# A change to a kernel

A Trainium2 kernel in raw Bass. Each change is traced through the code before it is run; then its result is given, and at the end why.

## The inputs

From the reference program:

~~~python
kernel_name = 'mk_adj_resnorm_d2_adj_r2_546a28'
_drawn_inputs = setup_inputs
def setup_inputs(seed: int=0):
    np.random.seed(seed)
    _w = jnp.asarray
    def _rec_inputs():
        import jax
        import jax.numpy as jnp
        _gk = jax.random.key(seed)
        x = -0.0004776 + 1.001 * jax.random.normal(jax.random.fold_in(_gk, 1), (1354, 512), jnp.float32)
        _a = jax.random.bernoulli(jax.random.fold_in(_gk, 2), 0.00295421, (1354, 1354))
        _a = jnp.logical_or(_a, jnp.eye(1354, dtype=bool))
        _af = _a.astype(jnp.float32)
        adj = _af
        return (x, adj)
    x, adj = _rec_inputs()
    def _L0_gnn_setup():
        import jax, jax.numpy as jnp
        import numpy as np
        N, H, E, HEADS = (1500, 512, 10000, 8)
        DK = H // HEADS
        key = jax.random.key(seed)
        k1, k2, k3, k4 = jax.random.split(key, 4)
        inst_feature = jax.random.normal(k1, (N, H), dtype=jnp.float32)
        rel_pair_index = jax.random.randint(k2, (E, 2), 0, N, dtype=jnp.int64)
        agg = jnp.zeros((N, N), dtype=jnp.float32)
        agg = agg.at[rel_pair_index[:, 0], rel_pair_index[:, 1]].set(1.0)
        agg = agg.at[jnp.arange(N), jnp.arange(N)].set(1.0)
        std = float(np.sqrt(2.0 / (H + DK)))
        Wq = jax.random.normal(k3, (H, H), dtype=jnp.float32) * std
        Wk = jax.random.normal(k4, (H, H), dtype=jnp.float32) * std
        bq = jnp.zeros((H,), dtype=jnp.float32)
        bk = jnp.zeros((H,), dtype=jnp.float32)
        return {'inst_feature': inst_feature, 'aggregator_matrix': agg, 'rel_pair_index': rel_pair_index, 'Wq': Wq, 'bq': bq, 'Wk': Wk, 'bk': bk}
    _L0_gnn_all = _L0_gnn_setup()
    _L0_gnn_in = {k: v for k, v in _L0_gnn_all.items() if k in ('rel_pair_index', 'Wq', 'bq', 'Wk', 'bk')}
    del _L0_gnn_all
    def _L1_gnn_setup():
        import jax, jax.numpy as jnp
        import numpy as np
        N = 4096
        IN_FEATURES = 512
        OUT_FEATURES = 512
        key = jax.random.key(seed)
        k_x, k_adj, k_w, k_b = jax.random.split(key, 4)
        x = jax.random.normal(k_x, (N, IN_FEATURES), dtype=jnp.float32)
        adj = jax.random.uniform(k_adj, (N, N), dtype=jnp.float32)
        stdv = 1.0 / np.sqrt(OUT_FEATURES)
        weight = jax.random.uniform(k_w, (IN_FEATURES, OUT_FEATURES), dtype=jnp.float32, minval=-stdv, maxval=stdv)
        bias = jax.random.uniform(k_b, (OUT_FEATURES,), dtype=jnp.float32, minval=-stdv, maxval=stdv)
        return {'x': x, 'adj': adj, 'weight': weight, 'bias': bias}
    _L1_gnn_all = _L1_gnn_setup()
    _L1_gnn_in = {k: v for k, v in _L1_gnn_all.items() if k in ('weight', 'bias')}
    del _L1_gnn_all
    return {'x': x, 'adj': adj, 'L0_gnn_rel_pair_index': _L0_gnn_in['rel_pair_index'], 'L0_gnn_Wq': _L0_gnn_in['Wq'], 'L0_gnn_bq': _L0_gnn_in['bq'], 'L0_gnn_Wk': _L0_gnn_in['Wk'], 'L0_gnn_bk': _L0_gnn_in['bk'], 'L1_gnn_weight': _L1_gnn_in['weight'], 'L1_gnn_bias': _L1_gnn_in['bias']}
def setup_inputs(seed=0):
    import zlib
    import numpy as np
    out = dict(_drawn_inputs(seed))
    spreads = {'L0_gnn_bq': (0.0, 2.0), 'L0_gnn_bk': (0.0, 2.0)}
    factors = {'L0_gnn_Wq': 40.394, 'L0_gnn_Wk': 46.139, 'L1_gnn_bias': 3.95}
    for name, (base, spread) in spreads.items():
        noise = np.random.default_rng([zlib.crc32(name.encode()), seed]).standard_normal(out[name].shape)
        drawn = base * np.exp(spread * noise) if base else spread * noise
        out[name] = jnp.asarray(drawn.astype(out[name].dtype))
    for name, factor in factors.items():
        out[name] = (out[name] * factor).astype(out[name].dtype)
    return out
~~~

## The kernel

This version passes the check below. Parts that the changes do not touch are left out, as marked.

~~~python
import numpy as np
import concourse.bass as bass
from concourse import mybir
from contextlib import ExitStack
N = 1354
H = 512
E = 10000
HEADS = 8
DK = H // HEADS
P = 128
T = (N + P - 1) // P
LAST = N - (T - 1) * P
NP = T * P
KF = H // P
EP = P
EC = -(-E // EP)
SLOTS = 64
TOP = 8
LOOKED = 47
LEFT = EC - LOOKED
EB = 4
WP = P // 2
WORD_ONE = 2.0 ** -6
LOOKS = (LEFT + EB - 1) // EB
HOT_PARTS = 3
FIRST_PARTS = ((0, 3), (3, 6), (6, 9), (9, T))
WORDS_BEFORE = {2: (2,), 3: (3,), 4: (4,), 5: (5, 6), 6: (7, 8), 7: (9, 10)}
CASTS_AFTER = {0: (4,), 1: (5,), 2: (6,), 3: (7, 8), 4: (9,), 5: (10,)}
LOOKS_IN = {8: (0, 1, 2, 3), 9: (4, 5, 6, 7)}
# ... lines 30 to 33 left out
SPANS = [(0, 512), (512, 1024), (1024, N)]
UNITS = KF * len(SPANS)
# ... lines 36 to 43 left out
WS = 256.0
WQS = 16.0
# ... lines 46 to 48 left out
FAR = 4096.0
GONE = -1e30
def resnorm_graph(nc, x, adj, pairs, pairs_left, b_qk, w1, b1, adj_t, adj_cols, wq_t, wk_t, adj_diag, out):
    f32, f16, i32 = mybir.dt.float32, mybir.dt.float16, mybir.dt.int32
# ... lines 53 to 55 left out
    with ExitStack() as ctx:
        def sb(name, shape, dt=f32):
            return ctx.enter_context(nc.sbuf_tensor(name, shape, dt))
        def sem(name):
# ... lines 60 to 76 left out
        wT = sb("wT", [P, 2, KF, H])
# ... lines 78 to 87 left out
        stackL = sb("stackL", [P, NP], f16)
# ... lines 89 to 94 left out
        ident = sb("ident", [P, P])
        ones = sb("ones", [P, P])
        ones16 = sb("ones16", [P, P], f16)
# ... lines 98 to 100 left out
        earlier = sb("earlier", [P, SLOTS])
        col_no = sb("col_no", [P, NP], f16)
# ... lines 103 to 127 left out
        wqk_hi = [a[:, 0:KF * H].rearrange("p (k o) -> p k o", k=KF)
                  for a in (cols[:, :].bitcast(f16), y[:, :, :].rearrange("p a h -> p (a h)").bitcast(f16))]
        wqk_lo = [hot[:, n * KF * H:(n + 1) * KF * H].rearrange("p (k o) -> p k o", k=KF) for n in range(2)]
        top_key = sb("top_key", [P, 2 * TOP])
        top_i = sb("top_i", [P, 4, TOP], i32)
        found = sb("found", [P, TOP])
        top3 = sb("top3", [P, TOP, 3], f16)
        flag = sb("flag", [P, TOP], f16)
        many = sb("many", [P, 1])
        some = sb("some", [P, 1])
        many16 = sb("many16", [P, 1], f16)
        seen = sb("seen", [P, TOP])
        total = sb("total", [P, 1])
        pos = sb("pos", [P, 3, TOP])
        pos16 = sb("pos16", [P, TOP], f16)
        pos_all = ed_cand[0:EP]
        slot = sb("slot", [P, 16])
# ... lines 145 to 148 left out
        def take(n):
            nonlocal at
            at += n
# ... lines 152 to 157 stand in the diff
        xsT, xoT = (a.bitcast(f16).rearrange("p (a n) -> p a n", a=2) for a in (xsT, xoT))
        qk = take(KF * P).rearrange("p (k two g) -> p k two g", k=KF, two=2)
        score = take(HEADS * EXTRA).rearrange("p (h g) -> p h g", h=HEADS)
        assert at <= 3 * KF * H
        bias_row = raw[0:1, 3 * KF * H - 2 * H:3 * KF * H - H]
        bias_hl = raw[0:1, 3 * KF * H - H:3 * KF * H].bitcast(f16).rearrange("p (a h) -> p a h", a=2)
        dT = onehot[:, 0:2 * KF * SLOTS].rearrange("p (a n) -> p a n", a=2)
        mix = xs[:, :, :, :].rearrange("p a t h -> p (a t h)").rearrange("p (a k i) -> p a k i", a=2, k=KF)
        d_adj, d_live, d_mask, d_score = (raw[:, n * N:(n + 1) * N] for n in range(4))
        d_x = raw[:, 4 * N:4 * N + H]
        d_prob, d_share = flat_stage[:, 0:N], flat_stage[:, N:2 * N]
        d_shareT = flat_stage[:, 2 * N:2 * N + NP].rearrange("p (k i) -> p k i", k=T)
# ... lines 170 to 173 left out
        d_no = sb("d_no", [P, 1])
        d_st = sb("d_st", [P, 12])
        d_s = sb("d_s", [P, 24])
        tr = [ctx.enter_context(nc.psum_tensor(f"tr{i}", [P, 512], f32)) for i in range(3)]
        tr16 = [b[:, :].bitcast(f16) for b in tr]
        acc = [ctx.enter_context(nc.psum_tensor(f"acc{i}", [P, 512], f32)) for i in range(5)]
        WORD, PRE, TOT, MANY, CMP = 0, EC, EC + TOP, EC + 2 * TOP, EC + 2 * TOP + 4
        edges_loaded, left_loaded, w1_loaded, wq_loaded, wk_loaded, bias_loaded = map(sem, ("edges_loaded", "left_loaded", "w1_loaded", "wq_loaded", "wk_loaded", "bias_loaded"))
        x_loaded = [sem(f"x_loaded{i}") for i in range(4)]
        adj_loaded = [sem(f"adj_loaded{i}") for i in range(RING)]
        diag_loaded, counts_stored, idx_ready, edges_looked_up = map(sem, ("diag_loaded", "counts_stored", "idx_ready", "edges_looked_up"))
        row_stored, col_stored, row_spread, col_spread = map(sem, ("row_stored", "col_stored", "row_spread", "col_spread"))
        y_stored = [sem(f"y_stored{i}") for i in range(YS)]
        pad_zeroed, consts, slot_consts, late_consts, bit_eye_ready = map(sem, ("pad_zeroed", "consts", "slot_consts", "late_consts", "bit_eye_ready"))
        dve_step, pool_step, edges_split = map(sem, ("dve_step", "pool_step", "edges_split"))
        x_hi, x_lo, w1_hi, w1_lo = map(sem, ("x_hi", "x_lo", "w1_hi", "w1_lo"))
        first_cast, adj_cast, words_done, words_folded, table_ready = map(sem, ("first_cast", "adj_cast", "words_done", "words_folded", "table_ready"))
        first_loaded = [sem(f"first_loaded{i}") for i in range(len(FIRST_PARTS))]
        hot_ready, looked, picked, selected = map(sem, ("hot_ready", "looked", "picked", "selected"))
        sums_done, coefs_ready = map(sem, ("sums_done", "coefs_ready"))
# ... lines 194 to 200 stand in the diff
        xsub_T, xobj_T, xsT_ready, xoT_ready, q_done, k_done = map(sem, ("xsub_T", "xobj_T", "xsT_ready", "xoT_ready", "q_done", "k_done"))
        xsT_hi, xoT_hi, wqk_hi_ready, wqk_lo_ready = map(sem, ("xsT_hi", "xoT_hi", "wqk_hi_ready", "wqk_lo_ready"))
        cols_in, cols_laid, scores_ready, scores_spread = map(sem, ("cols_in", "cols_laid", "scores_ready", "scores_spread"))
        live_done, exps_in, exps_done, shares_ready, mixed = map(sem, ("live_done", "exps_in", "exps_done", "shares_ready", "mixed"))
        qk_read, change_ready, change_T, dT_hi, dT_lo = map(sem, ("qk_read", "change_ready", "change_T", "dT_hi", "dT_lo"))
        dS_done, right_hi, right_lo, low_ready = map(sem, ("dS_done", "right_hi", "right_lo", "low_ready"))
        bias_row_loaded, bias_split, biased, ones_laid, out_done, z_ready, z_moments, z_root = map(sem, ("bias_row_loaded", "bias_split", "biased", "ones_laid", "out_done", "z_ready", "z_moments", "z_root"))
        z_stats, z_normed, z_half_normed = map(sem, ("z_stats", "z_normed", "z_half_normed"))
        map_clear, map_idx_ready, map_zeroed, map_marked = map(sem, ("map_clear", "map_idx_ready", "map_zeroed", "map_marked"))
        general_in, rows_in, general_step, early_read = map(sem, ("general_in", "rows_in", "general_step", "early_read"))
        turn = sem("turn")
        out_stored = [sem(f"out_stored{i}") for i in range(4)]
        last_stored = [sem(f"last_stored{i}") for i in range(2)]
# ... lines 214 to 227 left out
        def overflow(eng):
            eng.wait_ge(count_ready, 1)
            return eng.If(eng.value_load(count_i[0:1, 0:1], min_val=0, max_val=E) > SLOTS)
        def general_sp(sp):
# ... lines 232 to 238 left out
            sp.wait_ge(map_marked, 16 * EC)
# ... lines 240 to 244 left out
        def general_pool(pool):
            pool.wait_ge(map_idx_ready, 1)
            pool.wait_ge(map_zeroed, 16 * T)
            for c in range(EC):
                nc.gpsimd.indirect_dma_start(
                    out=live_flat, out_offset=bass.IndirectOffsetOnAxis(ap=ed_idx[0:EP, c:c + 1], axis=0),
                    in_=ones[0:EP, 0:1], in_offset=None, bounds_check=N * N - 1, oob_is_err=False).then_inc(map_marked, 16)
                pool.wait_ge(map_marked, 16 * (c + 1))
            pool.wait_ge(turn, FINISHED)
        def general_pe(pe):
            mm = nc.tensor.matmul
# ... lines 256 to 304 left out
        def general_act(act):
# ... lines 306 to 314 left out
            with act.Fori(0, T) as t:
# ... lines 316 to 332 left out
                A.activation(d_st[:, 10:11], d_st[:, 7:8], ACT.Sqrt, bias=eps[:]).then_inc(turn, 1)
                act.wait_ge(turn, at + TAIL + 7)
                A.activation(d_x1, d_y, ACT.Identity, bias=d_st[:, 9:10], scale=d_st[:, 8:9]).then_inc(turn, 1)
            act.wait_ge(turn, FINISHED)
        def general_dve(dve):
# ... lines 338 to 341 left out
            def step(ins):
                nonlocal k
                k += 1
                ins.then_inc(general_step, 1)
                dve.wait_ge(general_step, base + k)
# ... lines 347 to 421 left out
            V.memset(mix[:, :, :, N:NP], 0.0).then_inc(turn, 1)
            with dve.Fori(0, KF) as f:
# ... lines 424 to 427 left out
                for b, (i, j) in enumerate(SPANS):
# ... lines 429 to 431 left out
                    last = V.scalar_tensor_tensor(low, acc[b][:, 0:j - i], 1.0 / XS, high, ALU.mult, ALU.subtract)
# ... lines 433 to 447 left out
        def _(sp):
# ... lines 449 to 457 left out
            sp.dma_start(x_sb[64:LAST, T - 1, :], x[(T - 1) * P + 64:N, :]).then_inc(x_loaded[3], 16)
# ... lines 459 to 479 left out
            sp.dma_start(bias_row[:, :], b1.rearrange("(o h) -> o h", o=1)).then_inc(bias_row_loaded, 16)
# ... lines 481 to 483 left out
            sp.dma_start(wT[:, 0], wq_t.rearrange("(k p) o -> p k o", p=P)).then_inc(wq_loaded, 16)
            sp.dma_start(wT[:, 1], wk_t.rearrange("(k p) o -> p k o", p=P)).then_inc(wk_loaded, 16)
            sp.wait_ge(bias_split, 2)
            sp.dma_start(stackR[BIAS_ROW:BIAS_ROW + 1, :, :], bias_hl[:, :, :]).then_inc(biased, 16)
# ... lines 488 to 500 left out
        def _(pool):
# ... lines 502 to 504 left out
            nc.gpsimd.memset(ones16[:], 1.0).then_inc(pool_step, 1)
            nc.gpsimd.memset(ones[:], 1.0).then_inc(pool_step, 1)
            nc.gpsimd.memset(ident[:], 0.0).then_inc(pool_step, 1)
# ... lines 508 to 516 left out
            nc.gpsimd.affine_select(out=ident[:], in_=ident[:], compare_op=ALU.not_equal, fill=1.0,
                                    base=0, pattern=[[-1, P]], channel_multiplier=1).then_inc(slot_consts, 1)
            nc.gpsimd.affine_select(out=below16[:], in_=ones16[:], compare_op=ALU.is_gt, fill=0.0,
# ... lines 520 to 522 left out
            nc.gpsimd.memset(earlier[:], 1.0).then_inc(late_consts, 1)
            for half in range(2):
                pool.wait_ge(late_consts, 1 + half)
                part = earlier[64 * half:64 * half + 64, :]
                nc.gpsimd.affine_select(out=part, in_=part, compare_op=ALU.is_gt, fill=0.0,
                                        base=0, pattern=[[-1, SLOTS]], channel_multiplier=1).then_inc(late_consts, 1)
            pool.wait_ge(late_consts, 3)
            nc.gpsimd.iota(col_no[:], pattern=[[1, NP]], base=0, channel_multiplier=0,
                           allow_small_or_imprecise_dtypes=True).then_inc(late_consts, 1)
            pool.wait_ge(idx_ready, 1)
            for c in range(LOOKED):
                nc.gpsimd.indirect_dma_start(
                    out=ed_adj[0:EP, c:c + 1], out_offset=None, in_=adj_flat,
                    in_offset=bass.IndirectOffsetOnAxis(ap=ed_idx[0:EP, c:c + 1], axis=0)).then_inc(edges_looked_up, 16)
            pool.wait_ge(top_ready, 1)
            for c in range(TOP):
# ... lines 539 to 547 stand in the diff
                in_offset=bass.IndirectOffsetOnAxis(ap=slot_i[:, 1:2], axis=0)).then_inc(xobj_in, 16)
            nc.gpsimd.indirect_dma_start(
                out=xsub, out_offset=None, in_=x,
# ... lines 551 to 561 left out
            pool.wait_ge(ones_laid, 1)
            for rows_in in (cols_in, xsub_in, xobj_in, gsub_in):
                pool.wait_ge(rows_in, 16)
            nc.gpsimd.tensor_copy(stackL[0:BIAS_ROW, 0:N], col_rows).then_inc(cols_laid, 1)
# ... lines 566 to 569 left out
        def _(act):
# ... lines 571 to 579 left out
            def root(s, floor):
                return nc.scalar.activation(s[:, 10:11], s[:, 7:8], ACT.Sqrt, bias=floor)
            def high_x(g):
                act.wait_ge(x_loaded[g], 16 if g < 3 else 48)
                for t in range(*FIRST_PARTS[g]):
                    nc.scalar.mul(xs[:, 0, t, :], x_sb[:, t, :], XS).then_inc(x_hi, 1)
# ... lines 586 to 590 left out
            for k in range(T):
                nc.scalar.mul(bit_eye[:, k, 0:WP], fold_eye[:], WORD_ONE * 2 ** k).then_inc(bit_eye_ready, 1)
# ... lines 593 to 597 left out
            for i in range(T):
                act.wait_ge(moments_ready, i + 1)
                act.wait_ge(coefs_ready, i + 1)
                root(st[:, i % 2], eps_row[:, i:i + 1]).then_inc(root_ready, 1)
                act.dma_start(sums_dram[i * P:(i + 1) * P, 0:H], y4(i)).then_inc(y_stored[i % YS], 16)
                for t in CASTS_AFTER.get(i, ()):
# ... lines 604 to 609 stand in the diff
                act.wait_ge(x1_ready, i + 1)
                nc.scalar.mul(x1s[:, 0, i, :], x_sb[:, i, :], XS).then_inc(x1_hi, 1)
            def mix_high(u):
# ... lines 613 to 621 stand in the diff
            nc.scalar.mul(wqk_hi[1], wT[:, 1], WQS).then_inc(wqk_hi_ready, 1)
            act.wait_ge(bias_row_loaded, 16)
            nc.scalar.mul(bias_hl[:, 0], bias_row[:, :], WS).then_inc(bias_split, 1)
            for u in range(3):
# ... lines 626 to 633 stand in the diff
            nc.scalar.mul(xsT[:, 0], tr[1][:, 0:KF * SLOTS], XS).then_inc(xsT_hi, 1)
            act.wait_ge(k_done, 1)
            act.wait_ge(bias_loaded, 16)
            for k in range(KF):
                last = nc.scalar.activation(kT_slots[:, k * SLOTS:(k + 1) * SLOTS], tr[2][:, k * SLOTS:(k + 1) * SLOTS],
# ... lines 639 to 663 stand in the diff
            for t in range(T):
                act.wait_ge(z_moments, t + 1)
                root(st[:, t % 2], eps[:]).then_inc(z_root, 1)
                act.wait_ge(z_stats, t + 1)
                part = y4(t) if t < T - 1 else y4(t)[:, 0:HALF]
                nc.scalar.activation(part, part, ACT.Identity, bias=st[:, t % 2, 9:10],
                                     scale=st[:, t % 2, 8:9]).then_inc(z_normed, 1)
# ... lines 671 to 674 left out
        def _(dve):
            steps = 0
            def step(ins):
                nonlocal steps
                steps += 1
                ins.then_inc(dve_step, 1)
                dve.wait_ge(dve_step, steps)
# ... lines 682 to 714 left out
            def split_x(t):
                dve.wait_ge(x_hi, t + 1)
                V.scalar_tensor_tensor(xs[:, 1, t, :], x_sb[:, t, :], XS, xs[:, 0, t, :],
                                       ALU.mult, ALU.subtract).then_inc(x_lo, 1)
# ... lines 719 to 728 left out
            def coefs(ts):
                dve.wait_ge(dve_step, steps)
                col = slice(ts[0], ts[-1] + 1)
                step(V.scalar_tensor_tensor(gain[:, col], counts[:, col, 0], XS, two_c0[:, col], ALU.mult, ALU.add))
                step(V.reciprocal(gain[:, col], gain[:, col]))
                step(V.tensor_tensor(inv[:, col], gain[:, col], neg_c0[:, col], ALU.mult))
                step(V.tensor_scalar(inv[:, col], inv[:, col], 1.0, None, ALU.add))
                V.scalar_tensor_tensor(eps_row[:, col], inv[:, col], EPS, inv[:, col], ALU.mult, ALU.mult).then_inc(coefs_ready, len(ts))
# ... lines 737 to 742 left out
            def hot_part(n):
                a, b = LEFT * EP * n // HOT_PARTS, LEFT * EP * (n + 1) // HOT_PARTS
                dve.wait_ge(row_spread, 16)
                V.tensor_scalar(hot[:, a:b], hot[:, a:b], row_no[:, 0:1], None, ALU.is_equal).then_inc(hot_ready, 1)
            def pick(n):
                dve.wait_ge(looked, n + 1)
                dve.wait_ge(col_spread, 16)
                part, bank = edge_slice(n), tr[n % 2]
                V.scalar_tensor_tensor(hot[:, part], cols[:, part], row_no[:, 0:1], bank[:, 0:part.stop - part.start],
                                       ALU.is_equal, ALU.mult).then_inc(picked, 1)
            def mix_low(u):
                i, j = SPANS[u // KF]
                dve.wait_ge(mix_hi, u + 1)
                V.scalar_tensor_tensor(mix[:, 1, u % KF, i:j], mix_bank(u)[:, 0:j - i], 1.0 / XS, mix[:, 0, u % KF, i:j],
                                       ALU.mult, ALU.subtract).then_inc(mix_lo, 1)
# ... lines 758 to 771 left out
            def add_sums(i):
                dve.wait_ge(sums_done, i + 1)
                dve.wait_ge(coefs_ready, i + 1)
                if i >= YS:
                    dve.wait_ge(x1_ready, i - YS + 1)
                    dve.wait_ge(y_stored[i % YS], 16 * (i // YS))
                V.scalar_tensor_tensor(y4(i), sum_bank(i)[:, :], gain[:, i:i + 1], x_sb[:, i, :],
                                       ALU.mult, ALU.add).then_inc(y_ready, 1)
                dve.wait_ge(y_ready, i + 1)
                if i >= 2:
                    dve.wait_ge(x1_ready, i - 1)
                moments(st[:, i % 2], y4(i)).then_inc(moments_ready, 1)
# ... lines 784 to 786 left out
            def low_x1(i):
                dve.wait_ge(x1_hi, i + 1)
                V.scalar_tensor_tensor(x1s[:, 1, i, :], x_sb[:, i, :], XS, x1s[:, 0, i, :],
                                       ALU.mult, ALU.subtract).then_inc(x1_lo, 1)
# ... lines 791 to 794 left out
            def left_candidates():
# ... lines 796 to 804 left out
                V.tensor_scalar(ti[:, 3], pos[0:EP, 0], -1.0, 0.0, ALU.add, ALU.max).then_inc(top_ready, 1)
            def left_over():
                step(V.scalar_tensor_tensor(ed_junk[0:EP, LOOKED:EC], left_cand, 0.0, ones[0:EP, 0:LEFT], ALU.is_gt, ALU.mult, accum_out=many[0:EP]))
                step(V.tensor_scalar(many[0:EP], many[0:EP], float(TOP), FAR, ALU.is_gt, ALU.mult))
            def top_candidates():
                nonlocal steps
                dve.wait_ge(edges_looked_up, 16 * LOOKED)
                V.scalar_tensor_tensor(cand[:, 0:LOOKED], ed_adj[0:EP], 1.0, ekey[:, 0:LOOKED], ALU.is_equal, ALU.mult).then_inc(dve_step, 1)
                steps += 1
                dve.wait_ge(top_found, 16 * TOP)
                step(V.scalar_tensor_tensor(cand[:, LOOKED:LOOKED + TOP], got, 1.0, left_key, ALU.is_equal, ALU.mult))
                step(V.max(best, cand[:, 0:LOOKED + TOP]))
                V.tensor_scalar(flag[0:EP], best, 0.0, None, ALU.is_gt).then_inc(flags_ready, 1)
# ... lines 818 to 823 left out
                steps += 3
            def many_candidates():
                step(V.scalar_tensor_tensor(ed_junk[0:EP, 0:LOOKED + TOP], cand[:, 0:LOOKED + TOP], 0.0, ones[0:EP, 0:LOOKED + TOP],
# ... lines 827 to 836 stand in the diff
                    dve.wait_ge(dve_step, steps)
                    V.tensor_scalar(fold_in[:, 0, :], folded[:], 2 ** T - 1, None, ALU.bitwise_and).then_inc(dve_step, 1)
                    V.tensor_scalar(fold_in[:, 1, :], folded[:], T, None, ALU.logical_shift_right).then_inc(dve_step, 1)
# ... lines 840 to 873 stand in the diff
            dve.wait_ge(numbered, 1)
            tot = acc[3][:, TOT:TOT + TOP]
            step(V.tensor_tensor_scan(seen[:], ones[:, 0:TOP], tot, 0.0, ALU.mult, ALU.add))
            step(V.tensor_tensor(pos[:, 0], seen[:], tot, ALU.subtract))
            step(V.tensor_tensor(pos[:, 1], pos[:, 0], acc[3][:, PRE:PRE + TOP], ALU.add))
            step(V.tensor_tensor(pos16[0:EP], pos[0:EP, 1], pos[0:EP, 2], ALU.add))
            V.tensor_tensor(onehot[0:EP].rearrange("p (f c) -> p f c", f=P), pos16[0:EP].unsqueeze(1).broadcast_to([EP, P, TOP]),
                            slot_no[0:EP], ALU.is_equal).then_inc(onehot_ready, 1)
            many_candidates()
# ... lines 883 to 907 stand in the diff
            step(V.tensor_tensor_reduce(out=junk, in0=same[:, 0:SLOTS], in1=earlier[:], scale=1.0, scalar=0.0,
                                        op0=ALU.mult, op1=ALU.max, accum_out=dup_row))
            step(V.tensor_tensor_reduce(out=junk, in0=keq, in1=earlier[:], scale=1.0, scalar=0.0,
                                        op0=ALU.mult, op1=ALU.max, accum_out=dup_key))
# ... lines 912 to 919 stand in the diff
            V.scalar_tensor_tensor(xsT[:, 1], tr[1][:, 0:KF * SLOTS], XS, xsT[:, 0], ALU.mult, ALU.subtract).then_inc(xsT_ready, 1)
            dve.wait_ge(w1_hi, 1)
            V.scalar_tensor_tensor(whl[:, 1], w1_raw, WS, whl[:, 0], ALU.mult, ALU.subtract).then_inc(w1_lo, 1)
# ... lines 923 to 925 left out
            for k in range(KF):
                last = V.scalar_tensor_tensor(qk[:, k], tr[1][:, k * SLOTS:(k + 1) * SLOTS].unsqueeze(1).broadcast_to([P, 2, SLOTS]),
                                              bias_q[:, k:k + 1],
# ... lines 929 to 935 stand in the diff
            dve.wait_ge(dots_done, 1)
            step(V.tensor_scalar(sc, tr[2][:, 0:HEADS], 1.0 / (XS * WQS * np.sqrt(DK)), keep, ALU.mult, ALU.mult))
            step(V.tensor_scalar(sc, sc, gone, None, ALU.add))
            V.tensor_tensor(spread[0:64].rearrange("p (h g) -> p h g", h=HEADS), eye.unsqueeze(1).broadcast_to([64, HEADS, SLOTS]),
                            sc[0:64].unsqueeze(2).broadcast_to([64, HEADS, SLOTS]), ALU.mult).then_inc(scores_ready, 1)
            step(V.tensor_scalar(keq, same[:, 0:SLOTS], -1.0, -GONE, ALU.add, ALU.mult))
# ... lines 942 to 945 left out
            dve.wait_ge(scores_spread, 1)
            step(V.tensor_tensor(score[:, :, 0:SLOTS], tr[1][:, :].rearrange("p (h g) -> p h g", h=HEADS),
                                 keq.unsqueeze(1).broadcast_to([P, HEADS, SLOTS]), ALU.add))
# ... lines 949 to 955 stand in the diff
            plain, off = slot[:, 7:8], slot[:, 9:10]
            step(V.tensor_tensor(off, gsub[:, H:H + 1], aii, ALU.subtract))
            step(V.tensor_tensor(plain, off, tr[2][:, HEADS:HEADS + 1], ALU.subtract))
# ... lines 959 to 980 left out
            step(V.tensor_tensor(vv, cdw[:, 2:3], cdw[:, 0:1], ALU.subtract))
            step(V.tensor_tensor(vv, vv, keep, ALU.mult))
            V.tensor_scalar(vsame[0:64], same[0:64], vv[0:64], None, ALU.mult).then_inc(shares_ready, 1)
            n = small[:, 64:68]
            step(V.tensor_tensor(n[:, 0:1], cdw[:, 0:1], aii, ALU.mult))
            step(V.scalar_tensor_tensor(n[:, 1:2], cdw[:, 1:2], 1.0, n[:, 0:1], ALU.add, ALU.subtract))
            step(V.tensor_scalar(n[:, 2:3], both, cdw[:, 0:1], 1.0 / A0, ALU.mult, ALU.mult))
# ... lines 988 to 998 stand in the diff
            dve.wait_ge(slot_root, 2)
            step(scale_shift(norm_b))
# ... lines 1001 to 1008 stand in the diff
            V.scalar_tensor_tensor(stackR[64:P, 1, :], dx1[64:P, :], WS, stackR[64:P, 0, :], ALU.mult, ALU.subtract).then_inc(right_lo, 1)
# ... lines 1010 to 1015 stand in the diff
            def finish_stats(t):
                dve.wait_ge(z_root, t + 1)
                scale_shift(st[:, t % 2]).then_inc(z_stats, 1)
            for t in range(T - 1):
# ... lines 1020 to 1022 left out
                V.scalar_tensor_tensor(y4(t), out_bank(t)[:, :], 1.0 / WS, x_sb[:, OUT_ORDER[t], :], ALU.mult, ALU.add).then_inc(z_ready, 1)
# ... lines 1024 to 1031 left out
            for n, (a, b) in enumerate(LAST_PARTS):
                part = y4(t)[:, a:b]
                dve.wait_ge(out_done, T + n)
                V.scalar_tensor_tensor(part, last_bank(n)[:, 0:b - a], 1.0 / WS, x_sb[:, OUT_ORDER[t], a:b],
# ... lines 1036 to 1050 left out
        def _(pe):
            mm = nc.tensor.matmul
# ... lines 1053 to 1071 left out
            def look(n):
# ... lines 1073 to 1077 left out
                if n >= 2:
                    pe.wait_ge(picked, n - 1)
                mm(tr[n % 2][:, 0:part.stop - part.start], table[:], hot[:, part], start=True, stop=True).then_inc(looked, 1)
# ... lines 1081 to 1083 left out
            for g, (a, b) in enumerate(FIRST_PARTS):
                ks = range(a, b)
# ... lines 1086 to 1096 left out
            def select(n):
                pe.wait_ge(picked, n + 1)
# ... lines 1099 to 1102 left out
            for i in range(2, T):
# ... lines 1104 to 1107 left out
                looks = LOOKS_IN.get(i, ())
                for n, (a, b) in enumerate(zip(LOOK_AT, LOOK_AT[1:] + (T,))):
                    if looks:
                        look(looks[n])
                    sum_neighbours(i, range(a, b), range(2))
                    if i == T - 1 and n == 0:
                        for c in range(LOOKS):
                            select(c)
            def mix_rows(first, last):
                for u, k in MIX_ORDER[first:last]:
                    i, j = SPANS[u // KF]
                    f = u % KF
                    if k == 0 and 2 <= u < 4:
                        pe.wait_ge(y_ready, T - 3 + u)
                    elif k == 0 and u >= 4:
                        pe.wait_ge(mix_lo, u - 3)
                    if u == 0:
                        pe.wait_ge(x1_lo, k + 1)
                    for half in range(2):
                        ins = mm(mix_bank(u)[:, 0:j - i], x1s[0:width[k], half, k, f * P:(f + 1) * P], adjT[0:width[k], k, i:j],
# ... lines 1128 to 1158 stand in the diff
                    for k in range(KF):
                        for m, (w, a) in enumerate(((hi, 0), (hi, 1), (lo, 0))):
                            last = mm(bank[:, o * SLOTS:(o + 1) * SLOTS], w[:, k, o * P:(o + 1) * P],
# ... lines 1162 to 1189 stand in the diff
                for n, (a, b) in enumerate(((0, 0), (0, 1), (1, 0))):
# ... lines 1191 to 1197 stand in the diff
                    for m, (a, b) in enumerate(((0, 0), (0, 1), (1, 0))):
                        last = mm(bank, mix[:, a, k, t * P:(t + 1) * P], whl[:, b, k, columns], start=(k == 0 and m == 0), stop=False)
                return last
# ... lines 1201 to 1203 left out
            with overflow(pe):
                for n in range(EARLY):
                    mm(out_bank(n)[:, :], ones16[:], whl[:, 0, 0, :], start=False, stop=True)
# ... lines 1207 to 1209 left out
            def correct(bank, n, columns):
# ... lines 1211 to 1217 left out
                for half in range(2):
                    last = mm(bank, stackL[:, t * P:(t + 1) * P], stackR[:, half, columns], start=False, stop=(half == 1))
# ... lines 1220 to 1267 left out
~~~

## The check

Each version is built for the chip and then run in the instruction-level simulator with its race detector on. The run must end, and the outputs must be finite and agree with the reference within bounds. A version can fail by a data race, a semaphore race, a deadlock, NaN or inf, wrong values, a read of memory that it has not written, or a refusal by the build. The simulator fills memory that was never written with NaN and refuses most reads of bytes that still belong to an earlier tile.

## Change 1, to the kernel above

~~~diff
--- before.py
+++ after.py
@@ -152,6 +152,7 @@
             return raw[:, at - n:at]
         EXTRA = SLOTS + 3
         xsub, xobj, spread, same, keq, vsame, small = map(take, (H, H, H, P, SLOTS, P, 80))
+        subs16 = spread.bitcast(f16)
         head_of = take(2)
         gsub, q, kk, dx1 = map(take, (GW, H, H, H))
         xsT, xoT, kT_slots = (take(KF * SLOTS) for _ in range(3))
@@ -194,7 +195,7 @@
         y_ready, stats_ready, x1_ready, x1_hi, x1_lo = map(sem, ("y_ready", "stats_ready", "x1_ready", "x1_hi", "x1_lo"))
         mix_done, mix_hi, mix_lo, keys_ready, dots_done = map(sem, ("mix_done", "mix_hi", "mix_lo", "keys_ready", "dots_done"))
         moments_ready, root_ready, slot_moments, slot_root = map(sem, ("moments_ready", "root_ready", "slot_moments", "slot_root"))
-        top_ready, top_found, flags_ready, numbered, many_ready, onehot_ready, compacted = map(sem, ("top_ready", "top_found", "flags_ready", "numbered", "many_ready", "onehot_ready", "compacted"))
+        top_ready, top_found, flags_ready, numbered, many_ready, many_counted, onehot_ready, compacted = map(sem, ("top_ready", "top_found", "flags_ready", "numbered", "many_ready", "many_counted", "onehot_ready", "compacted"))
         count_ready = sem("count_ready")
         slot_idx_ready, xsub_in, xobj_in, gsub_in = map(sem, ("slot_idx_ready", "xsub_in", "xobj_in", "gsub_in"))
         spread_ready, subs_spread, same_ready = map(sem, ("spread_ready", "subs_spread", "same_ready"))
@@ -539,9 +540,6 @@
                 nc.gpsimd.indirect_dma_start(
                     out=found[0:EP, c:c + 1], out_offset=None, in_=adj_flat,
                     in_offset=bass.IndirectOffsetOnAxis(ap=top_i[0:EP, 3, c:c + 1], axis=0)).then_inc(top_found, 16)
-            pool.wait_ge(edges_looked_up, 16 * LOOKED)
-            pool.wait_ge(top_found, 16 * TOP)
-            nc.gpsimd.memset(stackL[0:64, :], 1.0).then_inc(ones_laid, 1)
             pool.wait_ge(slot_idx_ready, 1)
             nc.gpsimd.indirect_dma_start(
                 out=xobj, out_offset=None, in_=x,
@@ -604,6 +602,10 @@
                     cast_adj(t)
                 if i == T - 1:
                     act.dma_start(sums_dram.rearrange("(t p) c -> p t c", p=P)[:, :, H:GW], counts[:, :, :]).then_inc(counts_stored, 16)
+                if i == T - 2:
+                    act.wait_ge(picked, LOOKS)
+                    act.wait_ge(wq_loaded, 16)
+                    nc.scalar.mul(wqk_hi[0], wT[:, 0], WQS).then_inc(wqk_hi_ready, 1)
                 act.wait_ge(stats_ready, i + 1)
                 nc.scalar.activation(x_sb[:, i, :], y4(i), ACT.Identity, bias=st[:, i % 2, 9:10],
                                      scale=st[:, i % 2, 8:9]).then_inc(x1_ready, 1)
@@ -613,9 +615,6 @@
                 i, j = SPANS[u // KF]
                 act.wait_ge(mix_done, u + 1)
                 nc.scalar.mul(mix[:, 0, u % KF, i:j], mix_bank(u)[:, 0:j - i], 1.0 / XS).then_inc(mix_hi, 1)
-            act.wait_ge(picked, LOOKS)
-            act.wait_ge(wq_loaded, 16)
-            nc.scalar.mul(wqk_hi[0], wT[:, 0], WQS).then_inc(wqk_hi_ready, 1)
             for b in range(2):
                 act.wait_ge(y_stored[b], 16 * len(range(b, T, YS)))
             act.wait_ge(wk_loaded, 16)
@@ -626,8 +625,9 @@
                 mix_high(u)
             act.wait_ge(w1_loaded, 16)
             nc.scalar.mul(whl[:, 0], w1_raw, WS).then_inc(w1_hi, 1)
-            for u in range(3, 5):
-                mix_high(u)
+            act.wait_ge(late_consts, 4)
+            nc.scalar.activation(stackL[0:64, :], col_no[0:64, :], ACT.Identity, bias=ones[0:64, 0:1], scale=0.0).then_inc(ones_laid, 1)
+            mix_high(3)
             act.wait_ge(xobj_T, 1)
             nc.scalar.mul(xoT[:, 0], tr[2][:, 0:KF * SLOTS], XS).then_inc(xoT_hi, 1)
             act.wait_ge(xsub_T, 1)
@@ -639,25 +639,26 @@
                                             ACT.Identity, bias=bias_col[:, 1, k:k + 1], scale=1.0 / (XS * WQS))
             last.then_inc(keys_ready, 1)
             nc.scalar.activation(table_loader[:, 1:2], eps[:], ACT.Exp)
+            mix_high(4)
             mix_high(5)
-            mix_high(6)
             act.wait_ge(exps_in, 1)
             nc.scalar.activation(score, score, ACT.Exp).then_inc(exps_done, 1)
             nc.scalar.activation(table_loader[:, 2:3], eps[:], ACT.Sqrt)
             act.wait_ge(slot_moments, 1)
             root(st[:, 0], eps[:]).then_inc(slot_root, 1)
+            mix_high(6)
             mix_high(7)
-            mix_high(8)
             act.wait_ge(slot_moments, 2)
             root(st[:, 1], eps[:]).then_inc(slot_root, 1)
+            mix_high(8)
             mix_high(9)
-            mix_high(10)
             act.wait_ge(change_T, 1)
             nc.scalar.mul(dT[:, 0, :], tr[0][:, 0:KF * SLOTS], XS).then_inc(dT_hi, 1)
             act.wait_ge(change_ready, 1)
             nc.scalar.mul(stackR[64:P, 0, :], dx1[64:P, :], WS).then_inc(right_hi, 1)
             act.wait_ge(dS_done, 1)
             nc.scalar.mul(stackR[0:BIAS_ROW, 0, :], tr[2][0:BIAS_ROW, :], 1.0 / XS).then_inc(right_hi, 1)
+            mix_high(10)
             mix_high(11)
             with overflow(act):
                 general_act(act)
@@ -827,10 +828,14 @@
                                             ALU.is_gt, ALU.mult, accum_out=some[0:EP]))
                 V.tensor_scalar(many16[0:EP], some[0:EP], many[0:EP], float(TOP), ALU.add, ALU.is_gt).then_inc(many_ready, 1)
             for i in range(T):
-                if i == T - 1:
-                    low_x1(T - 2)
+                looks = LOOKS_IN.get(i + 1, ())
+                for n in looks[:1]:
+                    pick(n)
+                if i == T - 2:
+                    coefs(WORDS_BEFORE[7])
+                add_sums(i)
+                if i == T - 2:
                     left_candidates()
-                add_sums(i)
                 for t in WORDS_BEFORE.get(i + 1, ()):
                     fold(t)
                 if i == 6:
@@ -840,34 +845,37 @@
                     steps += 2
                     dve.wait_ge(dve_step, steps)
                     V.tensor_copy(table[:], fold_in[:, :, :].rearrange("p a w -> p (a w)")).then_inc(table_ready, 1)
-                if i + 1 in WORDS_BEFORE:
+                if i + 1 in WORDS_BEFORE and i != 6:
                     coefs(WORDS_BEFORE[i + 1])
-                looks = LOOKS_IN.get(i + 1, ())
-                for n in looks[:1]:
+                for n in looks[1:2]:
                     pick(n)
+                if i == T - 1:
+                    low_x1(T - 2)
                 scale_shift_of(i)
-                for n in looks[1:2]:
+                for n in looks[2:3]:
                     pick(n)
                 if 1 <= i < T - 1:
                     low_x1(i - 1)
-                for n in looks[2:]:
+                for n in looks[3:]:
                     pick(n)
                 if 4 <= i < 4 + HOT_PARTS:
                     hot_part(i - 4)
+            def low_weights(n, ks):
+                dve.wait_ge(wqk_hi_ready, n + 1)
+                for k in ks:
+                    V.scalar_tensor_tensor(wqk_lo[n][:, k], wT[:, n, k], WQS, wqk_hi[n][:, k], ALU.mult, ALU.subtract).then_inc(wqk_lo_ready, 1)
+            left_over()
+            V.memset(mix[:, :, :, N:NP], 0.0)
+            low_weights(0, range(0, 2))
             low_x1(T - 1)
-            V.memset(mix[:, :, :, N:NP], 0.0)
-            left_over()
-            for n in range(2):
-                dve.wait_ge(wqk_hi_ready, n + 1)
-                V.scalar_tensor_tensor(wqk_lo[n], wT[:, n], WQS, wqk_hi[n], ALU.mult, ALU.subtract).then_inc(wqk_lo_ready, 1)
-                mix_low(n)
+            low_weights(0, range(2, KF))
+            low_weights(1, range(KF))
             dve.wait_ge(slot_consts, 3)
             step(V.tensor_copy(slot_no[:, :, :], slot_of[:, :].unsqueeze(2).broadcast_to([P, P, TOP])))
             dve.wait_ge(bias_loaded, 16)
             step(V.tensor_scalar(bias_q[:, :], bias_col[:, 0, :], XS * WQS, None, ALU.mult))
-            mix_low(2)
-            dve.wait_ge(bias_split, 1)
-            V.scalar_tensor_tensor(bias_hl[:, 1], bias_row[:, :], WS, bias_hl[:, 0], ALU.mult, ALU.subtract).then_inc(bias_split, 1)
+            for u in range(2):
+                mix_low(u)
             top_candidates()
             dve.wait_ge(flags_ready, 1)
             step(V.tensor_scalar(pos[0:EP, 2], flag[0:EP], -FAR, FAR, ALU.mult, ALU.add))
@@ -883,25 +891,25 @@
             dve.wait_ge(compacted, 1)
             step(V.tensor_copy(slot[:, 0:3], acc[3][:, CMP:CMP + 3]))
             V.tensor_copy(slot_i[:], slot[:, 0:2]).then_inc(slot_idx_ready, 1)
+            sub, col, valid = slot[:, 3:4], slot[:, 1:2], slot[:, 2:3]
+            step(V.tensor_scalar(slot[:, 5:6], valid, -1.0, FAR, ALU.add, ALU.mult))
+            step(V.tensor_tensor(sub, slot[:, 0:1], slot[:, 5:6], ALU.add))
+            eye = ident[0:64, 0:64]
+            step(V.tensor_scalar(subs16[0:64, 0:64], eye, sub[0:64], None, ALU.mult))
+            step(V.tensor_scalar(subs16[0:64, 64:128], eye, sub[0:64], None, ALU.mult))
+            V.tensor_scalar(subs16[0:64, 128:192], eye, col[0:64], None, ALU.mult).then_inc(spread_ready, 1)
+            dve.wait_ge(many_counted, 1)
             step(V.scalar_tensor_tensor(total[:], acc[3][:, MANY:MANY + 1], 2.0 * SLOTS, seen[:, TOP - 1:TOP], ALU.mult, ALU.add))
             V.tensor_scalar(count_i[:], total[:], float(E), None, ALU.min).then_inc(count_ready, 1)
             step(V.tensor_scalar(fits, total[:], float(SLOTS), None, ALU.is_le))
-            sub, key, valid = slot[:, 3:4], slot[:, 4:5], slot[:, 2:3]
-            step(V.tensor_scalar(slot[:, 5:6], valid, -1.0, FAR, ALU.add, ALU.mult))
-            step(V.tensor_tensor(sub, slot[:, 0:1], slot[:, 5:6], ALU.add))
-            step(V.scalar_tensor_tensor(key, sub, 2048.0, slot[:, 1:2], ALU.mult, ALU.add))
-            eye = ident[0:64, 0:64]
-            step(V.tensor_scalar(spread[0:64, 0:64], eye, sub[0:64], None, ALU.mult))
-            step(V.tensor_scalar(spread[0:64, 64:128], eye, sub[0:64], None, ALU.mult))
-            V.tensor_scalar(spread[0:64, 128:192], eye, key[0:64], None, ALU.mult).then_inc(spread_ready, 1)
             dve.wait_ge(late_consts, 4)
             V.tensor_scalar(stackL[64:P, :], col_no[64:P, :], sub[64:P], None, ALU.is_equal).then_inc(low_ready, 1)
-            mix_low(3)
+            mix_low(2)
             V.tensor_scalar(head_of[:, 0:1], row_no[:, 0:1], float(DK), None, ALU.is_lt)
             V.tensor_scalar(head_of[:, 1:2], row_no[:, 0:1], float(DK), None, ALU.is_ge)
             dve.wait_ge(subs_spread, 1)
             step(V.tensor_scalar(same, tr[0][:, 0:P], sub, None, ALU.is_equal))
-            V.tensor_scalar(keq, tr[0][:, P:P + SLOTS], key, None, ALU.is_equal).then_inc(same_ready, 1)
+            V.scalar_tensor_tensor(keq, tr[0][:, P:P + SLOTS], col, same[:, 0:SLOTS], ALU.is_equal, ALU.mult).then_inc(same_ready, 1)
             dve.wait_ge(same_ready, 1)
             dup_row, dup_key, rep, keep = small[:, 0:1], small[:, 1:2], small[:, 2:3], small[:, 3:4]
             junk = small[:, 16:80]
@@ -912,8 +920,9 @@
             step(V.scalar_tensor_tensor(rep, dup_row, 0.0, valid, ALU.is_equal, ALU.mult))
             step(V.tensor_tensor(rep, rep, fits, ALU.mult))
             step(V.scalar_tensor_tensor(keep, dup_key, 0.0, valid, ALU.is_equal, ALU.mult))
-            dve.wait_ge(xobj_T, 1)
-            mix_low(4)
+            dve.wait_ge(bias_split, 1)
+            V.scalar_tensor_tensor(bias_hl[:, 1], bias_row[:, :], WS, bias_hl[:, 0], ALU.mult, ALU.subtract).then_inc(bias_split, 1)
+            mix_low(3)
             dve.wait_ge(xoT_hi, 1)
             V.scalar_tensor_tensor(xoT[:, 1], tr[2][:, 0:KF * SLOTS], XS, xoT[:, 0], ALU.mult, ALU.subtract).then_inc(xoT_ready, 1)
             dve.wait_ge(xsT_hi, 1)
@@ -929,7 +938,7 @@
                                               kT_slots[:, k * SLOTS:(k + 1) * SLOTS].unsqueeze(1).broadcast_to([P, 2, SLOTS]),
                                               ALU.add, ALU.mult)
             last.then_inc(qk_read, 1)
-            mix_low(5)
+            mix_low(4)
             sc = small[:, 4:12]
             gone = slot[:, 6:7]
             step(V.tensor_scalar(gone, keep, -1.0, -GONE, ALU.add, ALU.mult))
@@ -949,7 +958,7 @@
             top = small[:, 16:24]
             step(V.reduce_max(top, score[:, :, 0:SLOTS + 2], AX.X))
             V.tensor_tensor(score, score, top.unsqueeze(2).broadcast_to([P, HEADS, EXTRA]), ALU.subtract).then_inc(exps_in, 1)
-            mix_low(6)
+            mix_low(5)
             dve.wait_ge(gsub_in, 16)
             dve.wait_ge(live_done, 1)
             aii = gsub[:, H + 1:H + 2]
@@ -988,11 +997,11 @@
             step(V.tensor_tensor(n[:, 3:4], n[:, 1:2], n[:, 2:3], ALU.subtract))
             step(V.tensor_scalar(q, xsub, n[:, 3:4], None, ALU.mult))
             step(V.scalar_tensor_tensor(q, gsub[:, 0:H], n[:, 2:3], q, ALU.mult, ALU.add))
-            mix_low(7)
+            mix_low(6)
             dve.wait_ge(mixed, 1)
             step(V.tensor_tensor(q, q, tr[2][:, :], ALU.add))
             moments(norm_b, q).then_inc(slot_moments, 1)
-            mix_low(8)
+            mix_low(7)
             dve.wait_ge(slot_root, 1)
             step(scale_shift(norm_a))
             step(V.tensor_scalar(kk, kk, norm_a[:, 8:9], norm_a[:, 9:10], ALU.mult, ALU.add))
@@ -1001,8 +1010,8 @@
             step(V.tensor_scalar(q, q, norm_b[:, 8:9], norm_b[:, 9:10], ALU.mult, ALU.add))
             step(V.tensor_tensor(dx1, q, kk, ALU.subtract))
             V.tensor_scalar(dx1, dx1, rep, None, ALU.mult).then_inc(change_ready, 1)
+            mix_low(8)
             mix_low(9)
-            mix_low(10)
             dve.wait_ge(dT_hi, 1)
             V.scalar_tensor_tensor(dT[:, 1, :], tr[0][:, 0:KF * SLOTS], XS, dT[:, 0, :], ALU.mult, ALU.subtract).then_inc(dT_lo, 1)
             dve.wait_ge(right_hi, 1)
@@ -1010,6 +1019,7 @@
             dve.wait_ge(right_hi, 2)
             V.scalar_tensor_tensor(stackR[0:BIAS_ROW, 1, :], tr[2][0:BIAS_ROW, :], 1.0 / XS, stackR[0:BIAS_ROW, 0, :],
                                    ALU.mult, ALU.subtract).then_inc(right_lo, 1)
+            mix_low(10)
             mix_low(11)
             with overflow(dve):
                 general_dve(dve)
@@ -1128,31 +1138,31 @@
                                  start=(k == 0 and half == 0), stop=(k == T - 1 and half == 1))
                     if k == T - 1:
                         ins.then_inc(mix_done, 1)
-            mix_rows(0, 43)
+            mix_rows(0, 31)
             pe.wait_ge(flags_ready, 1)
             mm(acc[3][:, PRE:PRE + TOP], below16[0:EP, :], flag[0:EP, :], start=True, stop=True)
             mm(acc[3][:, TOT:TOT + TOP], ones16[0:EP, :], flag[0:EP, :], start=True, stop=True).then_inc(numbered, 1)
-            mix_rows(43, 48)
+            mix_rows(31, 37)
             pe.wait_ge(onehot_ready, 1)
-            pe.wait_ge(many_ready, 1)
-            mm(acc[3][:, MANY:MANY + 1], ones16[0:EP, :], many16[0:EP, :], start=True, stop=True)
             for c in range(TOP):
                 last = mm(acc[3][:, CMP:CMP + 3], onehot[0:EP, c:P * TOP:TOP], top3[0:EP, c, :], start=(c == 0), stop=(c == TOP - 1))
             last.then_inc(compacted, 1)
-            mix_rows(48, 54)
+            pe.wait_ge(many_ready, 1)
+            mm(acc[3][:, MANY:MANY + 1], ones16[0:EP, :], many16[0:EP, :], start=True, stop=True).then_inc(many_counted, 1)
+            mix_rows(37, 42)
             pe.wait_ge(spread_ready, 1)
-            mm(tr[0][:, 0:192], ones[0:64, :], spread[0:64, 0:192], start=True, stop=True).then_inc(subs_spread, 1)
-            mix_rows(54, 60)
+            mm(tr[0][:, 0:192], ones16[0:64, :], subs16[0:64, 0:192], start=True, stop=True).then_inc(subs_spread, 1)
+            mix_rows(42, 49)
             pe.wait_ge(xobj_in, 16)
             for k in range(KF):
                 last = nc.tensor.transpose(tr[2][:, k * SLOTS:(k + 1) * SLOTS], xobj[0:64, k * P:(k + 1) * P], ident[0:64, 0:64])
             last.then_inc(xobj_T, 1)
-            mix_rows(60, 63)
+            mix_rows(49, 52)
             pe.wait_ge(xsub_in, 16)
             for k in range(KF):
                 last = nc.tensor.transpose(tr[1][:, k * SLOTS:(k + 1) * SLOTS], xsub[0:64, k * P:(k + 1) * P], ident[0:64, 0:64])
             last.then_inc(xsub_T, 1)
-            mix_rows(63, 66)
+            mix_rows(52, 55)
             def project(bank, n, rows_T):
                 hi, lo = wqk_hi[n], wqk_lo[n]
                 for o in range(KF):
@@ -1162,28 +1172,28 @@
                                       rows_T[:, a, k * SLOTS:(k + 1) * SLOTS], start=(k == 0 and m == 0), stop=(k == KF - 1 and m == 2))
                 return last
             pe.wait_ge(xoT_ready, 1)
-            pe.wait_ge(wqk_lo_ready, 2)
+            pe.wait_ge(wqk_lo_ready, 2 * KF)
             project(tr[2], 1, xoT).then_inc(k_done, 1)
             pe.wait_ge(xsT_ready, 1)
             project(tr[1], 0, xsT).then_inc(q_done, 1)
-            mix_rows(66, 71)
+            mix_rows(55, 60)
             pe.wait_ge(qk_read, 1)
             for k in range(KF):
                 last = mm(tr[2][:, 2 * k:2 * k + 2], qk[:, k].rearrange("p two g -> p (two g)"), head_of, start=True, stop=True)
             last.then_inc(dots_done, 1)
-            mix_rows(71, 76)
+            mix_rows(60, 65)
             pe.wait_ge(scores_ready, 1)
             mm(tr[1][:, :], ones[0:64, :], spread[0:64, :], start=True, stop=True).then_inc(scores_spread, 1)
             mm(tr[2][:, HEADS:HEADS + 1], same[0:64, :], small[0:64, 3:4], start=True, stop=True).then_inc(live_done, 1)
-            mix_rows(76, 99)
+            mix_rows(65, 84)
             pe.wait_ge(shares_ready, 1)
             mm(tr[2][:, :], vsame[0:64, :], xobj[0:64, :], start=True, stop=True).then_inc(mixed, 1)
-            mix_rows(99, 124)
+            mix_rows(84, 111)
             pe.wait_ge(change_ready, 1)
             for k in range(KF):
                 last = nc.tensor.transpose(tr[0][:, k * SLOTS:(k + 1) * SLOTS], dx1[0:64, k * P:(k + 1) * P], ident[0:64, 0:64])
             last.then_inc(change_T, 1)
-            mix_rows(124, 129)
+            mix_rows(111, 116)
             pe.wait_ge(dT_lo, 1)
             pe.wait_ge(w1_lo, 1)
             for k in range(KF):
@@ -1191,7 +1201,7 @@
                     last = mm(tr[2][0:64, :], dT[:, a, k * SLOTS:(k + 1) * SLOTS], whl[:, b, k, :],
                               start=(k == 0 and n == 0), stop=(k == KF - 1 and n == 2))
             last.then_inc(dS_done, 1)
-            mix_rows(129, UNITS * T)
+            mix_rows(116, UNITS * T)
             def weigh(bank, n, columns):
                 t = OUT_ORDER[n]
                 for k in range(KF):
~~~

### Trace

**Step 1. Hunks in order.**
- `subs16 = spread.bitcast(f16)` is a new f16 view of the `spread` part of `raw`.
- `many_counted` is a new semaphore.
- Pool loses its memset of `stackL[0:64]` and two waits.
- ACT does `wqk_hi[0]` at i = T-2. It also takes over `ones_laid`, and each `mix_high` from 4 on moves later.
- DVE main loop: `pick`, `coefs(9,10)`, `left_candidates` and `low_x1(T-2)` move.
- The `wqk_lo` work is cut into 8 instructions, and `mix_low` moves later.
- DVE slots: spread work moves before the count, `key` is replaced by `col` and `same`, and `total` waits `many_counted`.
- PE: new `mix_rows` splits. The MANY matmul in `acc[3]` moves after the CMP matmuls. `subs_spread` uses f16, and `wqk_lo_ready` is waited for at 2*KF = 8.

**Step 2. Are f16 subjects exact?** `sub` is 0..1353, or 0 - 4096 = -4096 for an invalid slot, and `col` is at most 1353. f16 holds integers to 2048 and also 4096, so all are exact. Each PSUM column sums one nonzero term over 64 rows. The view spans 1024 f16 columns and 192 are used. DVE writes `spread` again for the scores only after waiting `subs_spread`, so the PE read is over. `ones16` and `subs16` are both f16.

**Step 3. Is the new `keq` equal to the old one?** `V.scalar_tensor_tensor(keq, tr[0][:, P:P + SLOTS], col, same[:, 0:SLOTS], ALU.is_equal, ALU.mult)` gives col-equal times subject-equal. Two invalid slots still match at -4096. It has one PSUM tensor and one SBUF tensor, which is legal. `same` was completed by `step`.

**Step 4. Ones by ACT.** 0.0 * col_no + 1 = 1, and col_no is finite after iota. `late_consts` counts 1 (memset), 2 and 3 (selects), 4 (iota), so 4 means iota is done. `ones` is a Pool memset counted by `pool_step`; its waits are in left-out lines, before this point of the Pool queue. Pool still waits `ones_laid` before writing `stackL[0:BIAS_ROW]`. What the removed waits `edges_looked_up` and `top_found` guarded is not visible: stackL has its own `sb` call, and no printed alias lies over it.

**Step 5. Loop order on DVE, T = 11, LOOKS = 8.** At i = 7 `pick(0)` comes before `add_sums(7)`. PE issues look 0 at its i = 8, and look 2 waits `picked` 1. PE's i = 8 likely needs nothing later than add_sums(6), already issued. `pick(4)` at i = 8 needs look 4, which needs `picked` 3, and those picks ran at i = 7. No cycle shows; lines 1104 to 1107 are left out.

`coefs((9, 10))` moves to i = 9 before `add_sums(9)`, whose wait is `coefs_ready` 10. Tiles 0..8 give 9, then the added 2 give 11. ACT's wait at i = 9 is also met. `counts_stored` follows coefs_ready 11.

`left_candidates` at i = 9 needs the selects, which PE runs at i = 10 after the first part of the sum. That needs picks 0..7, all done at i = 8.

`low_x1(9)` follows add_sums(10), and x1_hi 10 comes from ACT i = 9. ACT at i = 9 waits `picked` 8 and `wq_loaded`; the SP waits before that load are left out.

**Step 6. Weights.** `wqk_lo_ready` gets KF = 4 increments per weight, 8 in all, and PE waits 8. `hot` is overwritten after left_candidates, hence after the selects if that hidden body waits for them. `wqk_hi_ready` counts 1, then 2, both from ACT.

**Step 7. Do the mix splits deadlock?** MIX_ORDER is left out; take eleven rows per unit in sequence, so unit u ends at 11(u+1). DVE runs mix_low(0) and (1) before `top_candidates`, which need 22 rows, and PE has issued 31 before it waits `flags_ready`. mix_low(2) needs 33, and 42 precede subs_spread. mix_low(3) needs 44, before 55. mix_low(4) needs 55 and PE reaches 60. ACT's mix_high(5) before exps needs 66, beyond 65, but scores_ready does not depend on it, so PE goes on to 84. ACT's mix_high(9) before change_T needs 110, and PE has 111. Unit 10 starts at 110 and needs mix_lo 7, from mix_low(6), which precedes the `mixed` wait. Unit 11 needs mix_lo 8. It drains.

**Step 8. `acc[3]` after the reorder.** PE now does the CMP matmuls, with `last.then_inc(compacted, 1)`, then `pe.wait_ge(many_ready, 1)`, then `mm(acc[3][:, MANY:MANY + 1], ..., start=True, stop=True).then_inc(many_counted, 1)`.

DVE runs `many_candidates()`, whose last instruction raises `many_ready`, then `dve.wait_ge(compacted, 1)` and `step(V.tensor_copy(slot[:, 0:3], acc[3][:, CMP:CMP + 3]))`.

Could `many_ready` hold the MANY matmul until the copy is done? No: it is raised before DVE even waits `compacted`. So once `compacted` reaches 1, DVE reads columns CMP..CMP+2 while PE may write column MANY. `many_counted` is waited for only later, before `total`, so it does not cover the copy.

The columns are disjoint (MANY = 79 + 16 = 95, CMP = 99), but `acc[3]` is [P, 512] f32, 2 KiB, one bank, and both sides touch all four quadrants. The Trainium skill's PSUM page says two engines on one bank and quadrant at once raise PSUM_COLLISION even for disjoint columns, and that readers then mostly get wrong data. It asks for semaphores by bank and quadrant.

Before the change the MANY matmul preceded CMP on PE, whose matmuls complete in order, so `compacted` covered it. That order is now gone. `start=True` clears bits but not the CMP data, so the values themselves would survive without a collision.

**Step 9. Other waits.** The removed `dve.wait_ge(xobj_T, 1)` is implied by `xoT_hi`. `bias_split` still gets its second increment from DVE, and SP waits 2. Neither closes a cycle in the printed lines.

**Step 10. Weighing.** Arithmetic and counts close, and deadlock looks unlikely under the sequential order. The one fault met is the unordered PE write and DVE read of bank `acc[3]` around `compacted`. A checker by bank should report a data race there; one by bytes alone would let it through. The forecast is a PSUM bank conflict.

Verdict before the run: it fails with a data race (chance of passing: 30 in 100).

### Result

The version failed with a data race.

~~~text
PsumBankConflict: PSUM bank conflict (core 0): DVE READ(acc3) and the earlier PE WRITE(acc3) both use PSUM bank 6, partitions 0-31, and nothing orders them: the earlier instruction is PE instruction #560 and engine DVE is only synchronized with PE instructions through #559.
Prior Instruction I-3251 :  PE Matmult wait:S[many_ready]>=1 out=[dt.float32@acc3_set+95:[[512, 128], [1, 1]]] in=[dt.float16@many16_set:[[1, 128], [1, 1]], dt.float16@ones16_set:[[128, 128], [1, 128]]] start_tensor_calc=True stop_tensor_calc=True tile_size=(128, 128) tile_position=(0, 0)  update:S[many_counted]++1
Current Instruction I-1622 : DVE TensorCopy wait:S[compacted]>=1 out=[dt.float32@slot_set:[[16, 128], [1, 3]]] in=[dt.float32@acc3_set+99:[[512, 128], [1, 3]]]  update:S[dve_step]++1
~~~

## Trying a fix

Step 8 found it. PE instruction #560 (I-3251) writes `acc3` column 95 and raises `many_counted`; DVE's copy (I-1622) reads from column 99 of bank 6 after `compacted`, which covers PE only through #559.

~~~diff
--- before.py
+++ after.py
@@ -1148,8 +1148,8 @@
                 last = mm(acc[3][:, CMP:CMP + 3], onehot[0:EP, c:P * TOP:TOP], top3[0:EP, c, :], start=(c == 0), stop=(c == TOP - 1))
             last.then_inc(compacted, 1)
+            mix_rows(37, 42)
+            pe.wait_ge(spread_ready, 1)
             pe.wait_ge(many_ready, 1)
             mm(acc[3][:, MANY:MANY + 1], ones16[0:EP, :], many16[0:EP, :], start=True, stop=True).then_inc(many_counted, 1)
-            mix_rows(37, 42)
-            pe.wait_ge(spread_ready, 1)
             mm(tr[0][:, 0:192], ones16[0:64, :], subs16[0:64, 0:192], start=True, stop=True).then_inc(subs_spread, 1)
             mix_rows(42, 49)
~~~

DVE raises `spread_ready` after the copy's `step` wait, so the matmul now follows the read; `many_counted` orders it before `total`. DVE raises `spread_ready` before waiting for `many_counted`, so no cycle appears. `mix_low(2)` now waits behind rows 37 to 42, which likely need no third `mix_lo`. The larger risk is a second fault in left-out lines, such as an alias of `stackL` that the removed Pool waits protected. Chance of passing: 77 in 100.

The patched version passed the check.

The pass confirms that the copy and the MANY matmul are now ordered and that no cycle formed; the patched version was not run on a chip. The patch cures the fault and keeps `compacted` free of `many_ready`. It gives up running the MANY matmul before rows 37 to 42, and DVE's `total` now waits for it there. The forecast's remarks on `mix_lo` and on an alias of `stackL` guessed at left-out lines.

## Why change 1 failed

The Trainium skill's PSUM page decides the case: two engines on one bank and quadrant collide even at disjoint columns. In the first kernel the MANY matmul preceded the CMP matmuls on PE, which complete in order, so `compacted` covered it.

By that page a chip would be harmed where the two overlap in time: it raises PSUM_COLLISION and the copy may take wrong slot data. No chip run is shown.

The trace in hindsight. Step 8 decided it and holds. In step 1 the phrase "each `mix_high` from 4 on moves later" is false. Only units 4, 6, 8 and 10 move past other ACT work; 5, 7, 9 and 11 keep their places. Steps 4, 5 and 6 rested partly on left-out lines, and step 7 on an assumed `MIX_ORDER` of eleven rows per unit. The failing run settles that the checker works by bank here. The pass of the patched version, which keeps the new splits, settles in the simulator the deadlock doubt of step 7 for that version.

To carry over. When a matmul is moved behind the one that raises a semaphore, check every PSUM access of another engine, read or write, that relies on that semaphore against the moved write by bank and quadrant, not by column.
